# A change to a kernel

A Trainium2 kernel in raw Bass. Each change is traced through the code before it is run; then its result is given, and at the end why.

## The inputs

From the reference program:

~~~python
kernel_name = 'mk_seq_preln_d2_jaxref_r8_ac7c82'
~~~

The reference program's inputs, by name, type and shape:

~~~text
L0_attn_x: float32 [1, 2048, 128]
L0_attn_w_qkv: float32 [128, 384]
L0_attn_w_out: float32 [128, 128]
L0_ffn_base_w: float32 [128, 128]
L0_ffn_base_b: float32 [128]
L0_ffn_gate_w: float32 [10, 128]
L0_ffn_lora_A: float32 [8, 16, 128]
L0_ffn_lora_B: float32 [8, 128, 16]
L1_attn_ln_gamma: float32 [128]
L1_attn_ln_beta: float32 [128]
L1_attn_Wq: float32 [128, 1024]
L1_attn_Wk: float32 [128, 1024]
L1_attn_Wv: float32 [128, 1024]
L1_attn_Wo: float32 [1024, 128]
L1_ffn_w_gate: int32 [384, 128]
L1_ffn_w_up: int32 [384, 128]
L1_ffn_w_down: int32 [128, 384]
~~~

## The kernel

This version passes the check below. Parts that the changes do not touch are left out, as marked.

~~~python
from contextlib import ExitStack
import concourse.bass as bass
import numpy as np
from concourse import mybir
F32 = mybir.dt.float32
F16 = mybir.dt.float16
BF16 = mybir.dt.bfloat16
I32 = mybir.dt.int32
U16 = mybir.dt.uint16
ALU = mybir.AluOpType
ACT = mybir.ActivationFunctionType
AX = mybir.AxisListType
P = 128
T = 2048
NT = T // P
EPS = 1e-5
W0 = 32
H0 = 16
D0 = P // H0
G0 = 4
HG = H0 // G0
NB = T // (2 * W0)
SC0 = float(D0) ** -0.5
VW = HG * D0 + 1
NE, NTRUE, RANK = 10, 8, 16
NZ = NTRUE * RANK + NE
LORA_SCALE = 2.0
H1 = 16
D1 = 64
NP = H1 // 2
HALF = 1024
CENTRE = T // 2
TW = 2 * T - P
ROW_M = 64
ROW_A = 96
NA = 6
M_UNIT = 64.0
M_UNIT_TWICE = float(np.array([M_UNIT] * 2, np.float16).view(np.float32)[0])
NORM_OF = (0, 1, 3, 4)
HID = 384
NH = HID // P
WSCALE = 1.0 / 127.0
POOL_SUMS = [1, 2, 4, 5, 6, 8, 9, 10, 12, 13, 14]
DVE_SUMS = [3, 7, 11, 15]
ND = len(DVE_SUMS)
def bcast(ap, dim, n):
    a = ap.unsqueeze(dim)
    shape = list(a.shape)
    shape[dim] = n
    return a.broadcast_to(shape)
def prep_items():
    items = [("proj", i, c) for i in range(2) for c in range(T // 512)]
    items += [("value", c) for c in range(T // 512)]
    for h in range(2):
        items += [("max", h, t, c) for t in range(NT) for c in range(T // 512)]
        items.append(("mrow", h))
    return items
MAX_FROM = 7
SLOTS = 4
def main_schedule():
# ... lines 61 to 65 left out
    def room(k):
        J = k // SLOTS % NT
        if J == 0:
            return (0.6, 0.6, 0, 0)[k % SLOTS]
        return 0.5 if J - 1 in DVE_SUMS or J == 1 else 1
    first = MAX_FROM * SLOTS
    whole = sum(room(k) for k in range(first, len(slots)))
    at = upto = 0
# ... lines 74 to 77 left out
        at = to
    for q in range(2):
        base = q * NT * SLOTS
# ... lines 81 to 84 left out
def banked(item):
    return item[0] not in ("recip", "scale")
PREP = prep_items()
SCHED = main_schedule()
FLAT = [x for s in SCHED for x in s if banked(x)]
NPREP = len(PREP)
NMAIN = len(FLAT)
assert NPREP % 2 == 0 and NMAIN % 2 == 0
def numbered(s):
    g = sum(banked(x) for k in SCHED[:SLOTS * s] for x in k)
    out = []
    for k in SCHED[SLOTS * s:SLOTS * s + SLOTS]:
        out.append([])
        for x in k:
            out[-1].append((x, g))
            g += banked(x)
    return out
def build(nc, io):
    ctx = ExitStack()
    with ctx:
        def sb(name, shape, dt):
            return ctx.enter_context(nc.sbuf_tensor(name, shape, dt))
        def sem(name):
            return ctx.enter_context(nc.semaphore(name))
        ps = ctx.enter_context(nc.psum_tensor("ps", [P, 8, 512], F32))
# ... lines 110 to 115 left out
        QA = sb("QA", [P, 2, 2, T], F16)
        KA = sb("KA", [P, 2, 2, T], F16)
        QB = sb("QB", [P, 2, 2, T], F16)
        KL = sb("KL", [P, 2, 2, T], F16)
        KR = sb("KR", [P, 2, 2, T], F16)
        arena = sb("arena", [P, 16384], F32)
        A16 = arena[:, :].bitcast(F16)
        HI = A16[:, 0:4096].rearrange("p (i t) -> p i t", i=2)
        LO = A16[:, 4096:8192].rearrange("p (i t) -> p i t", i=2)
# ... lines 125 to 144 left out
        rec_row = nc.dram_tensor("rec_row", (2, HALF), F32, kind="Internal").ap()
# ... lines 146 to 151 left out
        qT = A16[:, 4160:4160 + 2 * T].rearrange("p (a t) -> p a t", a=2)
# ... lines 153 to 158 left out
        RK = KA[:, 0].rearrange("p h t -> p (h t)")
        RK2 = KA[:, 1].rearrange("p h t -> p (h t)").bitcast(F32)
        sub_s = R32[:, 0:1024].rearrange("p (a n) -> p a n", a=2)
        exp_s = R32[:, 1024:2048].rearrange("p (a n) -> p a n", a=2)
        pT = RK[:, 0:2048].rearrange("p (a c n) -> p a c n", a=2, c=2)
        qm = RK[:, 2048:4096].rearrange("p (c n) -> p c n", c=2)
        qm_lo = R32b[:, 0:1024].bitcast(F16).rearrange("p (c n) -> p c n", c=2)
        qm_hi = R32b[:, 1024:2048].bitcast(F16).rearrange("p (c n) -> p c n", c=2)
        om1 = RK2[:, 0:256]
        om = RK2[:, 256:768].rearrange("p (a n) -> p a n", a=2)
        oT = RK2[:, 768:896]
        mx0 = RK2[:, 896:904]
        rc0 = RK2[:, 904:912]
# ... lines 172 to 212 left out
        set_up = sem("set_up")
        qk0, qk0_hi, qk0_ev = sem("qk0"), sem("qk0_hi"), sem("qk0_ev")
        v0, v0_hi, v0_ev = sem("v0"), sem("v0_hi"), sem("v0_ev")
        qmh, qml, s0, m0, sub0, e0 = (sem(n) for n in ("qmh", "qml", "s0", "m0", "sub0", "e0"))
        t0, hi0, lo0, pv0, rc_s, om1_s, om0 = (sem(n) for n in ("t0", "hi0", "lo0", "pv0", "rc_s", "om1_s", "om0"))
        sel0, ot0, y0, x0 = (sem(n) for n in ("sel0", "ot0", "y0", "x0"))
# ... lines 219 to 242 left out
        MX = [ps[:, 6, :], ps[:, 7, :]]
        S1 = [ps[:, 2 * h:2 * h + 2, :].rearrange("p b n -> p (b n)") for h in range(2)]
        PV = ps[:, 4:6, :].rearrange("p b n -> p (b n)")
        def await_bank(eng, b0, g):
            eng.wait_ge(mx_free[g % 2], b0 + (g // 2 + 1))
        def await_items(eng, b0, g):
            eng.wait_ge(mx_free[0], b0 + (g // 2 + 2))
            eng.wait_ge(mx_free[1], b0 + ((g + 1) // 2 + 1))
        @block.sync
        def _(sp):
            def await_values(*pairs):
                counts = [settled(sp, v) for _, v in pairs]
                sp.wait_ge(init, 3)
                for (s_, _), v in zip(pairs, counts):
                    sp.wait_ge(s_, v)
            def items(b0, g):
                return (mx_free[0], b0 + (g // 2 + 2)), (mx_free[1], b0 + ((g + 1) // 2 + 1))
# ... lines 260 to 272 left out
            def load_w1(m):
                await_values((w1c, m * 2 + 1))
                sp.dma_start(w1[:, :, :], io["w1"][m]).then_inc(ldp, 16)
            def load_tables(m, a):
                if not isinstance(m, int):
                    await_values((qk_done, m * (4 * NT) + (2 - 4 * NT)), (ts_done, m * 2))
                for h in range(2):
                    sp.dma_start(KL[ROW_A:ROW_A + NA, a, h, :], io["alibi_l"][m, h]).then_inc(ldt, 16)
                    sp.dma_start(KR[ROW_A:ROW_A + NA, a, h, :], io["alibi_r"][m, h]).then_inc(ldt, 16)
                    sp.dma_start(diag[:, a, h, :, :], io["diag"][m, h]).then_inc(ldt, 16)
                sp.dma_start(slope[:, a, :], io["slope"][m]).then_inc(ldt, 16)
            def load_wo(m, a):
                sp.dma_start(wo1[:, a, :], io["wo1"][m]).then_inc(ldw, 16)
# ... lines 286 to 298 left out
            def tail(H, b0, g):
                await_values(*items(b0, g))
                for h in range(2):
                    sp.dma_start(den_c[:, h, :], den_sb[64 * h:64 * h + 1, :]).then_inc(den_dma, 16)
                await_values((rec_done, H + 1))
                for h in range(2):
                    sp.dma_start(rec_row[h].rearrange("(p i) -> p i", p=P), rec_c[:, h, :]).then_inc(row_dma, 16)
                await_values((row_dma, H * 32 + 32))
                for h in range(2):
                    sp.dma_start(rec_b[64 * h:64 * h + 64, :],
                                 rec_row[h:h + 1, :].broadcast_to([64, HALF])).then_inc(rb_dma, 16)
# ... lines 310 to 340 left out
        def _(pe):
            def transposes(k, src, bank0=0):
                for c in range(4):
                    pe.wait_ge(ln_x, 4 * NORM_OF[k] + c + 1)
                    for j in range(4):
                        last = nc.tensor.transpose(ps[:, bank0 + c, j * P:(j + 1) * P],
                                                   src[:, 4 * c + j, :], ident[:, :])
                    last.then_inc(tr, 1)
            def three_parts(out, a, b, start=True, stop=True):
                nc.tensor.matmul(out, a[0], b[0], start=start, stop=False)
                nc.tensor.matmul(out, a[1], b[0], start=False, stop=False)
                return nc.tensor.matmul(out, a[0], b[1], start=False, stop=stop)
# ... lines 353 to 367 left out
            wc = slice(2 * P, 3 * P)
            for g in range(NB // 4):
                if g >= 4:
                    pe.wait_ge(v0_ev, g - 3)
                for j in range(4):
                    b = 4 * g + j
                    win = [xp[:, 2 * W0 * b:2 * W0 * b + 3 * W0] for xp in (xT_hi, xT_lo)]
                    out = ps[:, g % 4, j * P:(j + 1) * P]
                    for blk in range(2):
                        o = ps[64 * blk:64 * blk + 64, g % 4, j * P:(j + 1) * P]
                        w = [v[:, W0 * blk:W0 * blk + 2 * W0] for v in win]
                        last = three_parts(o, w, (w0_hi[:, wc], w0_lo[:, wc]))
                last.then_inc(v0, 1)
            def attn0(k, on, a, first):
                if on[0]:
                    b = k
                    pe.wait_ge(qmh, b + 1)
                    pe.wait_ge(qml, b + 1)
                    if not first or a >= 2:
                        pe.wait_ge(sub0, b - 1)
                    bank = a % 2
                    nc.tensor.matmul(ps[:, bank, :], ident_b[:, :], mask0[:, 1 if (first and a == 0) else 0, :],
                                     start=True, stop=False, skip_group_check=True)
                    for blk in range(2):
                        col = b * (2 * W0) + W0 * blk
                        kh = kT[:, 0, bass.ds(col, 2 * W0)]
                        kl = kT[:, 1, bass.ds(col, 2 * W0)]
                        for g in range(G0):
                            o = ps[:, bank, g * P + 64 * blk:g * P + 64 * blk + 64]
                            qs = slice(blk * 512 + g * P, blk * 512 + g * P + P)
                            end = blk == 1 and g == G0 - 1
                            nc.tensor.matmul(o, qm_hi[:, bank, qs], kh, start=False, stop=False, skip_group_check=True)
                            nc.tensor.matmul(o, qm_lo[:, bank, qs], kh, start=False, stop=False, skip_group_check=True)
                            last = nc.tensor.matmul(o, qm_hi[:, bank, qs], kl, start=False, stop=end,
                                                    skip_group_check=True)
                    last.then_inc(s0, 1)
                if on[1]:
                    b = k - 1
                    par = (a + 1) % 2
                    pe.wait_ge(e0, b + 1)
                    if not first or a >= 3:
                        pe.wait_ge(lo0, b - 1)
                    for g in range(G0):
                        last = nc.tensor.transpose(ps[:, 2 + par, g * P:(g + 1) * P],
                                                   exp_s[:, par, g * P:(g + 1) * P], ident[:, :])
                    last.then_inc(t0, 1)
                if on[2]:
                    b = k - 2
                    par = a % 2
                    pe.wait_ge(lo0, b + 1)
                    if not first or a >= 4:
                        pe.wait_ge(om0, b - 1)
                    for g in range(G0):
                        o = ps[:, 4 + par, g * 2 * VW:(g + 1) * 2 * VW]
                        pp = [pT[:, par, i, g * P:(g + 1) * P] for i in range(2)]
                        if isinstance(b, int):
                            vv = [v[:, b, g, :, :] for v in (v_hi, v_lo)]
                        else:
                            vv = [v[:, bass.ds(b, 1), g, :, :] for v in (v_hi, v_lo)]
                        vv = [v.rearrange("p a w -> p (a w)") if isinstance(b, int)
                              else v.rearrange("p b a w -> p (b a w)") for v in vv]
                        last = three_parts(o, pp, vv)
                    last.then_inc(pv0, 1)
                if on[3]:
                    b = k - 3
                    par = (a + 1) % 2
                    pe.wait_ge(om0, b + 1)
                    if not (first and a == 3):
                        pe.wait_ge(ot0, b)
                    for blk in range(2):
                        last = nc.tensor.matmul(ps[:, 6, blk * W0:(blk + 1) * W0],
                                                om[:, par, blk * P:(blk + 1) * P], sel[:, :], start=True, stop=True)
                    last.then_inc(sel0, 1)
                if on[4] and a % 2 == 0:
                    tile = on[4][0]
                    pe.wait_ge(ot0, tile * 2 + 2)
                    if not on[4][1]:
                        pe.wait_ge(x0, tile)
                    nc.tensor.matmul(ps[:, 7, 0:P], oT[:, :], wo0[:, :], start=True, stop=True).then_inc(y0, 1)
# ... lines 447 to 472 left out
            def item(it_, a, b0, g, info):
                kind = it_[0]
                bank = MX[g % 2]
                if not banked(it_):
                    return
                if kind == "proj":
# ... lines 479 to 508 left out
                elif kind == "out":
                    if info["wo_load"] is not None:
                        pe.wait_ge(ldw, info["wo_load"] * 16 + 16)
                    pe.wait_ge(o_done, info["H"] + 1)
# ... lines 513 to 516 left out
            def scores(a, h, Q, J):
                key = slice(J * P, J * P + P)
                for n in range(2):
                    q0 = HALF * Q + 512 * n
                    S = S1[h]
# ... lines 522 to 529 left out
                    if right < 4:
                        last = nc.tensor.matmul(S[:, 512 * n + right * P:512 * n + 512], KL[:, a, h, key],
                                                QB[:, a, h, q0 + right * P:q0 + 512], start=False,
                                                stop=not on_diag, skip_group_check=True)
                    if on_diag:
                        d = 512 * n + right * P
# ... lines 536 to 539 left out
            def values(a, J, n):
                cs = slice(512 * n, 512 * n + 512)
                nc.tensor.matmul(PV[0:64, cs], V1[:, a, J, 0:64], Pr[:, 0, J % 2, cs],
                                 start=J == 0, stop=J == NT - 1)
                last = nc.tensor.matmul(PV[64:128, cs], V1[:, a, J, 64:128], Pr[:, 1, J % 2, cs],
                                        start=J == 0, stop=J == NT - 1)
                if n == 1:
                    last.then_inc(pv_done, 1)
            def tensor_main(it, a):
                n = it * 2 + a
                b0 = n * (NMAIN // 2) + NPREP // 2
                for s in range(2 * NT):
                    Q, J = divmod(s, NT)
                    H = it * 4 + (2 * a + Q)
                    G = H * NT + J
# ... lines 555 to 559 left out
                    info = {"m": n + 1, "H": H, "wo": (1 - a) if Q == 0 else a,
                            "wo_load": n if Q else None}
                    for h in range(2):
                        pe.wait_ge(exp_done, G * 2 + (h + 1))
# ... lines 564 to 592 left out
            b0 = (NPREP + NP * NMAIN) // 2
            info = {"H": 2 * NP, "wo": 1, "wo_load": None}
            for g, i_ in enumerate((("den", 0), ("den", 1), ("out", 0), ("out", 1))):
                item(i_, 0, b0, g, info)
# ... lines 597 to 620 left out
        def _(act):
            def norm(k):
                for c in range(4):
                    cs = slice(512 * c, 512 * c + 512)
                    act.wait_ge(ln_c, 4 * k + c + 1)
                    nc.scalar.activation(wide[:, cs], xc_view[:, cs], ACT.Square).then_inc(ln_sq, 1)
                act.wait_ge(ln_v, k + 1)
                nc.scalar.activation(stat[:, 4, :], stat[:, 3, :], ACT.Sqrt).then_inc(ln_sd, 1)
            xc_view = QA[:, 0].rearrange("p h t -> p (h t)").bitcast(F32)
            norm(0)
            for c in range(4):
                act.wait_ge(tr, c + 1)
                nc.scalar.copy(xT_hi[:, W0 + 512 * c:W0 + 512 * c + 512], ps[:, c, :]).then_inc(hi_ev, 1)
            for i in range(2):
                dst = (qT[:, 0, :], kT[:, 0, W0:])[i]
                for c in range(4):
                    act.wait_ge(qk0, 4 * i + c + 1)
                    nc.scalar.copy(dst[:, 512 * c:512 * c + 512], ps[:, 4 + c, :]).then_inc(qk0_hi, 1)
            act.wait_ge(init, 2)
            for g in range(NB // 4):
                act.wait_ge(v0, g + 1)
                for blk in range(2):
                    rows = slice(64 * blk, 64 * blk + 64)
                    src = ps[rows, g % 4, :].rearrange("p (b g w) -> p (b g) w", b=4, g=G0)
                    dst = v_hi[rows, 4 * g:4 * g + 4, :, blk, 0:HG * D0].rearrange("p b g w -> p (b g) w")
                    last = nc.scalar.copy(dst, src)
                last.then_inc(v0_hi, 1)
            def attn0(k, on, a, first):
                if on[0]:
                    b = k
                    act.wait_ge(sub0, b + 1)
                    if not first or a >= 2:
                        act.wait_ge(t0, b - 1)
                    nc.scalar.activation(exp_s[:, a % 2, :], sub_s[:, a % 2, :], ACT.Exp, scale=SC0).then_inc(e0, 1)
                if on[1]:
                    b = k - 1
                    par = (a + 1) % 2
                    act.wait_ge(t0, b + 1)
                    if not first or a >= 3:
                        act.wait_ge(pv0, b - 1)
                    nc.scalar.copy(pT[:, par, 0, :], ps[:, 2 + par, :]).then_inc(hi0, 1)
                if on[3]:
                    b = k - 3
                    par = (a + 1) % 2
                    act.wait_ge(sel0, b + 1)
                    tile, is_first = on[3]
                    if par == 0 and not is_first:
                        act.wait_ge(y0, tile)
                    nc.scalar.copy(oT[:, 64 * par:64 * par + 64], ps[:, 6, 0:64]).then_inc(ot0, 1)
            run_attn0(act, attn0)
            norm(1)
            for c in range(4):
                act.wait_ge(tr, 4 + c + 1)
                nc.scalar.copy(ffT[:, 512 * c:512 * c + 512], ps[:, c, :]).then_inc(tr_ev, 1)
            for c in range(8):
                act.wait_ge(z_mm, c + 1)
                nc.scalar.copy(z[:, 2 * c:2 * c + 2, :].rearrange("p t n -> p (t n)"),
                               ps[:, 4 + c % 4, 0:2 * NZ]).then_inc(z_ev, 1)
            act.wait_ge(r_exp_in, 1)
            nc.scalar.activation(rt[:, 1].rearrange("p t e -> p (t e)"), rt[:, 0].rearrange("p t e -> p (t e)"),
                                 ACT.Exp).then_inc(r_exp, 1)
            for c in range(4):
                act.wait_ge(zt_mm, c + 1)
                nc.scalar.copy(zwT[:, 512 * c:512 * c + 512], ps[:, c, :]).then_inc(zt_ev, 1)
            norm(2)
            norm(3)
# ... lines 687 to 690 left out
            def item(it_, a, g0, g, m):
                kind = it_[0]
                bank = MX[g % 2]
                if kind == "proj":
                    _, i, c = it_
                    act.wait_ge(mx_full, g0 + 1 + g)
                    if i == 0 and c == 0 and not (isinstance(m, int) and m == 0):
                        act.wait_ge(asm[0], m * 64)
                        act.wait_ge(asm[1], m * 64)
# ... lines 700 to 711 left out
            def scalar_main(it, a):
                n = it * 2 + a
                g0 = n * NMAIN + NPREP
                for s in range(2 * NT):
                    Q, J = divmod(s, NT)
                    H = it * 4 + (2 * a + Q)
                    G = H * NT + J
                    todo = numbered(s)
                    for h in range(2):
# ... lines 721 to 726 left out
                        else:
                            k = POOL_SUMS.index(max(old, 1))
                            act.wait_ge(sum_pool, Ho * (2 * len(POOL_SUMS)) + (2 * k + h + 3))
                        nc.scalar.activation(Pr[:, h, J % 2, :], S1[h], ACT.Exp).then_inc(exp_done, 1)
                        for i_, g in (todo[h] if h == 0 else todo[1] + todo[2] + todo[3]):
                            item(i_, 1 - a, g0, g, n + 1)
# ... lines 733 to 747 left out
            for u in range(4 * NH):
# ... lines 749 to 751 left out
                nc.scalar.activation(silu[:, u % 2, :], ps[:, 4 + 2 * (u % 2), :], ACT.Silu,
                                     scale=WSCALE).then_inc(silu_s, 1)
        @block.vector
        def _(dve):
            chain = [0]
            def link(ins):
                chain[0] += 1
                ins.then_inc(dv, 1)
                dve.wait_ge(dv, chain[0])
# ... lines 761 to 763 left out
            def norm(k, src, dst):
                link(nc.vector.reduce_sum(stat[:, 0, :], src, AX.X))
                link(nc.vector.tensor_scalar(stat[:, 1, :], stat[:, 0, :], -1.0 / P, None, ALU.mult))
                for c in range(4):
                    tc_ = slice(4 * c, 4 * c + 4)
                    nc.vector.tensor_tensor(xc[:, tc_, :], src[:, tc_, :], bcast(stat[:, 1, tc_], 2, P),
                                            ALU.add).then_inc(ln_c, 1)
                for c in range(4):
                    tc_ = slice(4 * c, 4 * c + 4)
                    dve.wait_ge(ln_sq, 4 * k + c + 1)
                    last = nc.vector.reduce_sum(stat[:, 2, tc_], xn[:, tc_, :], AX.X)
                link(last)
                nc.vector.tensor_scalar(stat[:, 3, :], stat[:, 2, :], 1.0 / P, EPS, ALU.mult,
                                        ALU.add).then_inc(ln_v, 1)
                dve.wait_ge(ln_sd, k + 1)
                link(nc.vector.reciprocal(stat[:, 5, :], stat[:, 4, :]))
                for c in range(4):
                    tc_ = slice(4 * c, 4 * c + 4)
                    nc.vector.tensor_tensor(dst[:, tc_, :], xc[:, tc_, :], bcast(stat[:, 5, tc_], 2, P),
                                            ALU.mult).then_inc(ln_x, 1)
            dve.wait_ge(ld0, 16 * LD0)
            norm(0, x[:, :, :], xn)
            link(nc.vector.tensor_copy(w0_hi[:, :], w0[:, :]))
            nc.vector.tensor_tensor(w0_lo[:, :], w0[:, :], w0_hi[:, :], ALU.subtract).then_inc(w_split, 2)
            for c in range(4):
                dve.wait_ge(hi_ev, c + 1)
                cols = slice(W0 + 512 * c, W0 + 512 * c + 512)
                nc.vector.tensor_tensor(xT_lo[:, cols], ps[:, c, :], xT_hi[:, cols], ALU.subtract).then_inc(tr_ev, 1)
            for i in range(2):
                hi = (qT[:, 0, :], kT[:, 0, W0:])[i]
                lo = (qT[:, 1, :], kT[:, 1, W0:])[i]
                for c in range(4):
                    dve.wait_ge(qk0_hi, 4 * i + c + 1)
                    cs = slice(512 * c, 512 * c + 512)
                    nc.vector.tensor_tensor(lo[:, cs], ps[:, 4 + c, :], hi[:, cs], ALU.subtract).then_inc(qk0_ev, 1)
            for g in range(NB // 4):
                dve.wait_ge(v0_hi, g + 1)
                for blk in range(2):
                    rows = slice(64 * blk, 64 * blk + 64)
                    src = ps[rows, g % 4, :].rearrange("p (b g w) -> p (b g) w", b=4, g=G0)
                    cut = lambda v: v[rows, 4 * g:4 * g + 4, :, blk, 0:HG * D0].rearrange("p b g w -> p (b g) w")
                    last = nc.vector.tensor_tensor(cut(v_lo), src, cut(v_hi), ALU.subtract)
                last.then_inc(v0_ev, 1)
            dve.wait_ge(qk0_ev, 8)
            dve.wait_ge(v0_ev, NB // 4)
            hm = hmask[:, :].rearrange("p (h q) -> p h q", h=H0)
            def attn0(k, on, a, first):
                if on[0]:
                    b = k
                    par = a % 2
                    if not first or a >= 2:
                        dve.wait_ge(s0, b - 1)
                    for blk in range(2):
                        q = qT[:, 0, bass.ds(b * (2 * W0) + W0 * blk, W0)]
                        last = nc.vector.tensor_tensor(
                            qm_hi[:, par, blk * 512:blk * 512 + 512].rearrange("p (h q) -> p h q", h=H0),
                            bcast(q, 1, H0), hm, ALU.mult)
                    last.then_inc(qmh, 1)
                    dve.wait_ge(s0, b + 1)
                    sc = ps[:, par, :].rearrange("p (n k) -> p n k", k=2 * W0)
                    if not (first and a == 0):
                        dve.wait_ge(sub0, b)
                    nc.vector.reduce_max(mx0, sc, AX.X).then_inc(m0, 1)
                    dve.wait_ge(m0, b + 1)
                    if not first or a >= 2:
                        dve.wait_ge(e0, b - 1)
                    nc.vector.tensor_tensor(sub_s[:, par, :].rearrange("p (n k) -> p n k", k=2 * W0), sc,
                                            bcast(mx0, 2, 2 * W0), ALU.subtract).then_inc(sub0, 1)
                if on[1]:
                    b = k - 1
                    par = (a + 1) % 2
                    dve.wait_ge(hi0, b + 1)
                    if not first or a >= 3:
                        dve.wait_ge(pv0, b - 1)
                    nc.vector.tensor_tensor(pT[:, par, 1, :], ps[:, 2 + par, :], pT[:, par, 0, :],
                                            ALU.subtract).then_inc(lo0, 1)
                if on[2]:
                    b = k - 2
                    par = a % 2
                    dve.wait_ge(pv0, b + 1)
                    o = ps[:, 4 + par, 0:G0 * 2 * VW].rearrange("p (g a w) -> p a g w", g=G0, a=2)
                    if not (first and a == 2):
                        dve.wait_ge(om0, b)
                    rc = rc0.rearrange("p (a g) -> p a g", a=2)
                    nc.vector.reciprocal(rc, o[:, :, :, VW - 1]).then_inc(rc_s, 1)
                    t3 = om1.rearrange("p (a g w) -> p (a g) w", a=2, g=G0)
                    for blk in range(2):
                        last = nc.vector.tensor_tensor(t3[:, G0 * blk:G0 * blk + G0, :], o[:, blk, :, 0:VW - 1],
                                                       bcast(gmask[:, :], 1, G0), ALU.mult)
                    last.then_inc(om1_s, 1)
                    dve.wait_ge(rc_s, b + 1)
                    dve.wait_ge(om1_s, b + 1)
                    if not first or a >= 4:
                        dve.wait_ge(sel0, b - 1)
                    nc.vector.tensor_tensor(om[:, par, :].rearrange("p (n w) -> p n w", n=2 * G0), t3,
                                            bcast(rc0, 2, HG * D0), ALU.mult).then_inc(om0, 1)
                if on[4] and a % 2 == 0:
                    tile, _ = on[4]
                    dve.wait_ge(y0, tile + 1)
                    xt = x[:, bass.ds(tile, 1), :].rearrange("p a d -> p (a d)")
                    nc.vector.tensor_tensor(xt, ps[:, 7, 0:P], xt, ALU.add).then_inc(x0, 1)
            run_attn0(dve, attn0)
            dve.wait_ge(x0, NT)
            norm(1, x[:, :, :], xn)
            dve.wait_ge(z_ev, 8)
            dve.wait_ge(ldc, 16 * 6)
            lg = z[:, :, NTRUE * RANK:NZ]
            link(nc.vector.reduce_max(rs[:, 0, :], lg, AX.X))
            nc.vector.tensor_tensor(rt[:, 0], lg, bcast(rs[:, 0, :], 2, NE), ALU.subtract).then_inc(r_exp_in, 1)
            dve.wait_ge(r_exp, 1)
            cur = rt[:, 1]
            for r in range(2):
                link(nc.vector.reduce_max(rs[:, 1, :], cur, AX.X))
                link(nc.vector.tensor_tensor(rt[:, 2], cur, bcast(rs[:, 1, :], 2, NE), ALU.is_equal))
                link(nc.vector.tensor_tensor(rt[:, 3], rt[:, 2], bcast(rank10[:, :], 1, NT), ALU.mult))
                link(nc.vector.reduce_max(rs[:, 2, :], rt[:, 3], AX.X))
                link(nc.vector.tensor_tensor(rt[:, 4 + r], rt[:, 3], bcast(rs[:, 2, :], 2, NE), ALU.is_equal))
                if r == 0:
                    link(nc.vector.tensor_tensor(rt[:, 6], cur, rt[:, 4], ALU.subtract))
                    link(nc.vector.tensor_tensor(rt[:, 7], rt[:, 6], rt[:, 4], ALU.subtract))
                    cur = rt[:, 7]
            link(nc.vector.tensor_tensor(rt[:, 2], rt[:, 4], rt[:, 5], ALU.add))
            link(nc.vector.tensor_tensor(rt[:, 3], rt[:, 2], rt[:, 1], ALU.mult))
            link(nc.vector.reduce_sum(rs[:, 3, :], rt[:, 3, :, 0:NTRUE], AX.X))
            link(nc.vector.tensor_scalar(rs[:, 4, :], rs[:, 3, :], 0.0, None, ALU.is_equal))
            link(nc.vector.tensor_tensor(rs[:, 5, :], rs[:, 3, :], rs[:, 4, :], ALU.add))
            link(nc.vector.reciprocal(rs[:, 6, :], rs[:, 5, :]))
            link(nc.vector.tensor_scalar(rs[:, 7, :], rs[:, 6, :], LORA_SCALE, None, ALU.mult))
            link(nc.vector.tensor_tensor(rt[:, 6], rt[:, 3], bcast(rs[:, 7, :], 2, NE), ALU.mult))
            for t8 in range(2):
                ts_ = slice(8 * t8, 8 * t8 + 8)
                last = nc.vector.tensor_tensor(
                    zw[:, ts_, :].rearrange("p t (e r) -> p t e r", e=NTRUE),
                    z[:, ts_, 0:NTRUE * RANK].rearrange("p t (e r) -> p t e r", e=NTRUE),
                    bcast(rt[:, 6, ts_, 0:NTRUE], 3, RANK), ALU.mult)
            link(last)
            nc.vector.tensor_tensor(xc, x[:, :, :], bcast(bias0[:, :], 1, NT), ALU.add).then_inc(zw_s, 1)
            dve.wait_ge(zw_s, 1)
            for c in range(4):
# ... lines 903 to 910 left out
            for c in range(4):
                dve.wait_ge(tr, 8 + c + 1)
                cs = slice(512 * c, 512 * c + 512)
                nc.vector.tensor_scalar(ffT[:, cs], ps[:, c, :], gb[:, 0:1], gb[:, 1:2], ALU.mult,
                                        ALU.add).then_inc(gbt, 1)
                dve.wait_ge(hi_ev, 4 + c + 1)
# ... lines 917 to 919 left out
            def scale_distances(a, m, b0, h, g):
                await_items(dve, b0, g - 1)
                dve.wait_ge(ldc, 16 * 6)
                dve.wait_ge(ldt, m * 112 + 112)
                nc.vector.tensor_scalar(dist_h[:, :], dist[:, :], slope[:, a, h:h + 1], None,
                                        ALU.mult).then_inc(ts_done, 1)
                scaled = settled(dve, m * 2 + (h + 1))
                dve.wait_ge(ldc, 16 * 6)
                dve.wait_ge(ts_done, scaled)
            def maxima_done(m, b0, h, g, parts):
                await_items(dve, b0, g)
                nc.vector.reduce_max(nm[:, 0, h, :], mx2[:, h, :, 0:parts], AX.X).then_inc(nm1, 1)
                dve.wait_ge(nm1, m * 2 + (h + 1))
                nc.vector.tensor_scalar(nm[:, 1, h, :], nm[:, 0, h, :], -1.0 / M_UNIT, None,
                                        ALU.mult).then_inc(nm_done, 1)
            def item(it_, a, g0, b0, g, m, H, yhalf):
                kind = it_[0]
                bank = MX[g % 2]
                if kind == "proj":
# ... lines 939 to 941 left out
                    nc.vector.scalar_tensor_tensor(out=LO[:, i, cs], in0=bank, scalar=0.125 if i == 0 else 1.0,
                                                   in1=HI[:, i, cs], op0=ALU.mult,
                                                   op1=ALU.subtract).then_inc(mx_free[g % 2], 1)
                elif kind == "max":
# ... lines 946 to 952 left out
                    nc.vector.tensor_tensor_reduce(
                        out=junk[:, g % 2, :], in0=bank, in1=dist_h[:, c0:c0 + 512], scale=1.0, scalar=-3.0e38,
                        op0=ALU.add, op1=ALU.max, accum_out=mx2[:, h, tt, c:c + 1]).then_inc(mx_free[g % 2], 1)
                    if tt == NT - 1 and c == 3:
                        maxima_done(m, b0, h, g, 4)
                elif kind == "mrow":
# ... lines 959 to 961 left out
                    nc.vector.tensor_tensor(QB[rows, a, h, :].rearrange("p (t q) -> p t q", t=NT),
                                            bcast(bank[rows, 0:P], 1, NT), bcast(bmask[rows, :], 2, P),
                                            ALU.mult).then_inc(mx_free[g % 2], 1)
                elif kind == "recip":
                    dve.wait_ge(den_dma, H * 32 + 32)
                    nc.vector.reciprocal(rec_c[:, :, :], den_c[:, :, :]).then_inc(rec_done, 1)
                elif kind == "scale":
                    dve.wait_ge(rb_dma, H * 32 + 32)
                    dve.wait_ge(pv_evac, H + 1)
                    nc.vector.tensor_tensor(o_nrm[:, :], o_raw[:, :], rec_b[:, :], ALU.mult).then_inc(o_done, 1)
                elif kind == "out":
                    dve.wait_ge(mx_full, g0 + 1 + g)
# ... lines 974 to 988 left out
            def combine(H, h):
                dve.wait_ge(sum_pool, H * (2 * len(POOL_SUMS)) + (2 * len(POOL_SUMS) + 2))
                dve.wait_ge(sum_dve, H * (2 * ND) + (4 * ND))
                nc.vector.tensor_tensor(accD[:, h, :], accD[:, h, :], accP[:, h, :], ALU.add).then_inc(comb_done, 1)
            def vector_main(it, a):
# ... lines 994 to 996 left out
                for s in range(2 * NT):
                    Q, J = divmod(s, NT)
                    H = it * 4 + (2 * a + Q)
# ... lines 1000 to 1008 left out
            for g, i_ in enumerate(PREP):
                if i_[0] != "max":
                    item(i_, 0, 0, 0, g, 0, 0, 0)
                elif i_[3] == 0:
# ... lines 1013 to 1017 left out
                    for u in range(2):
                        c0 = T - P - P * tt + 1024 * u
                        bank0 = 4 * (tt % 2) + 2 * u
                        nc.vector.tensor_tensor_reduce(
                            out=(QA, KA)[tt % 2][:, 1, u, :].bitcast(F32),
                            in0=ps[:, bank0:bank0 + 2, :].rearrange("p b n -> p (b n)"),
                            in1=dist_h[:, c0:c0 + 1024], scale=1.0, scalar=-3.0e38,
                            op0=ALU.add, op1=ALU.max, accum_out=mx2[:, h, tt, u:u + 1]).then_inc(mx_free[u], 2)
                    if tt == NT - 1:
# ... lines 1027 to 1034 left out
            for h in range(2):
                combine(2 * NP - 1, h)
            for i_, g in ((("recip",), 0), (("scale",), 0), (("out", 0), 2), (("out", 1), 3)):
                item(i_, 0, g0, g0 // 2, g, 0, 2 * NP, 1)
            for c in range(4):
# ... lines 1040 to 1054 left out
            for c in range(4):
                for k in range(NH):
                    u = NH * c + k
                    dve.wait_ge(silu_s, u + 1)
                    nc.vector.scalar_tensor_tensor(out=hid[:, k, 512 * c:512 * c + 512],
                                                   in0=ps[:, 5 + 2 * (u % 2), :], scalar=WSCALE,
                                                   in1=silu[:, u % 2, :], op0=ALU.mult, op1=ALU.mult).then_inc(h_s, 1)
                if c:
                    residual(dve, nc, c - 1, ps, x, dn_mm, x4_s)
            residual(dve, nc, 3, ps, x, dn_mm, x4_s)
        @block.gpsimd
        def _(pool):
            nc.gpsimd.memset(xT_hi[:, 0:W0], 0.0)
            nc.gpsimd.memset(kT[:, :, 0:W0], 0.0)
            nc.gpsimd.memset(xT_lo[:, 0:W0], 0.0).then_inc(init, 1)
            pool.wait_ge(init, 1)
            nc.gpsimd.memset(v_hi.rearrange("p b g a w -> p (b g a w)"), 0.0)
            nc.gpsimd.memset(v_lo.rearrange("p b g a w -> p (b g a w)"), 0.0).then_inc(xb_s, 1)
            pool.wait_ge(xb_s, 1)
            nc.gpsimd.memset(v_hi[0:64, :, :, 0, VW - 1], 1.0).then_inc(xb_s, 1)
            pool.wait_ge(xb_s, 2)
            nc.gpsimd.memset(v_hi[64:128, :, :, 1, VW - 1], 1.0).then_inc(init, 1)
            pool.wait_ge(init, 2)
            hm = hmask[:, :].rearrange("p (h q) -> p h q", h=H0)
            pool.wait_ge(ld0, 16 * LD0)
            pool.wait_ge(qk0_ev, 4)
            def attn0(k, on, a, first):
                if on[0]:
                    b = k
                    par = a % 2
                    if not first or a >= 2:
                        pool.wait_ge(s0, b - 1)
                    for blk in range(2):
                        q = qT[:, 1, bass.ds(b * (2 * W0) + W0 * blk, W0)]
                        last = nc.gpsimd.tensor_tensor(
                            qm_lo[:, par, blk * 512:blk * 512 + 512].rearrange("p (h q) -> p h q", h=H0),
                            bcast(q, 1, H0), hm, ALU.mult)
                    last.then_inc(qml, 1)
            run_attn0(pool, attn0)
            flat = lambda K, rows: K[rows, :, :, :].rearrange("p a h t -> p (a h t)").bitcast(F32)
            pool.wait_ge(qml, NB)
            for K in (KL, KR):
                nc.gpsimd.memset(flat(K, slice(64, 128)), 0.0).then_inc(set_up, 1)
            pool.wait_ge(set_up, 2)
            for K in (KL, KR):
                nc.gpsimd.memset(flat(K, slice(ROW_M, ROW_M + NT)), M_UNIT_TWICE).then_inc(set_up, 1)
            pool.wait_ge(set_up, 4)
            pool.wait_ge(pv0, NB)
            nc.gpsimd.memset(arena[:, 12288:16384], 1.0)
            nc.gpsimd.memset(wo1[:, :, :], 0.0)
            nc.gpsimd.memset(ones1[:, :], 1.0)
            nc.gpsimd.memset(o_raw[:, :], 0.0).then_inc(pv_evac, 1)
            pool.wait_ge(pv_evac, 1)
            pool.wait_ge(f_mm, 4)
            nc.gpsimd.memset(flat(QB, slice(64, 128)), 0.0).then_inc(init, 1)
            pool.wait_ge(init, 3)
            def split(m):
                loaded = settled(pool, m * 16 + 16)
                pool.wait_ge(w1c, 1)
                pool.wait_ge(ldp, loaded)
                nc.gpsimd.tensor_copy(w1_hi[:, :, :], w1[:, :, :]).then_inc(w1s, 1)
                pool.wait_ge(w1s, m * 2 + 1)
                nc.gpsimd.tensor_tensor(w1_lo[:, :, :], w1[:, :, :], w1_hi[:, :, :], ALU.subtract).then_inc(w1s, 1)
                pool.wait_ge(w1s, m * 2 + 2)
                nc.gpsimd.memset(tick[:, :], 0.0).then_inc(w1c, 2)
            def pool_main(it, a):
                n = it * 2 + a
                await_items(pool, n * (NMAIN // 2) + NPREP // 2, -1)
                split(n + 1)
                for Q in range(2):
                    H = it * 4 + (2 * a + Q)
                    for k, J in enumerate(POOL_SUMS):
                        for h in range(2):
                            pool.wait_ge(exp_done, (H * NT + J) * 2 + (h + 3))
                            own = H * (2 * len(POOL_SUMS))
                            if k == 0:
                                pool.wait_ge(comb_done, H * 2 + (h + 1))
                                nc.gpsimd.tensor_tensor(accP[:, h, :], Pr[:, h, 0, :], Pr[:, h, 1, :],
                                                        ALU.add).then_inc(sum_pool, 1)
                            else:
                                pool.wait_ge(sum_pool, own + (2 * k + h + 1))
                                nc.gpsimd.tensor_tensor(accP[:, h, :], accP[:, h, :], Pr[:, h, J % 2, :],
                                                        ALU.add).then_inc(sum_pool, 1)
            nc.gpsimd.memset(tick[:, :], 0.0).then_inc(qk_done, 1)
            pool.wait_ge(qk_done, 1)
            for s_, v in ((pv_done, 2), (sum_pool, 2), (sum_dve, 2 * ND - 2), (mx_free[0], 1), (mx_free[1], 1),
                          (w1c, 1)):
                nc.gpsimd.memset(tick[:, :], 0.0).then_inc(s_, v)
                pool.wait_ge(s_, v)
            split(0)
            nc.gpsimd.memset(Pr[:, :, 1, :], 1.0).then_inc(set_up, 1)
            pool.wait_ge(set_up, 5)
            pool.wait_ge(tr, 12)
            nc.gpsimd.memset(wide[:, :], 0.0).then_inc(init, 1)
            pool.wait_ge(init, 4)
            nc.gpsimd.memset(tick[:, :], 0.0).then_inc(exp_done, 2)
            pool.wait_ge(exp_done, 2)
            with pool.Fori(0, NP // 2) as it:
                for a in range(2):
                    pool_main(it, a)
def settled(eng, value):
    if not isinstance(value, int):
        eng.compute_val(value)
    return value
def down(pe, nc, c, ps, hid, wd, h_s, dn_mm):
    pe.wait_ge(h_s, NH * (c + 1))
    for j in range(4):
        t = 4 * c + j
        for k in range(NH):
            last = nc.tensor.matmul(ps[:, c, j * P:(j + 1) * P], hid[:, k, t * P:(t + 1) * P], wd[:, k, :],
                                    start=k == 0, stop=k == NH - 1)
    last.then_inc(dn_mm, 1)
def residual(dve, nc, c, ps, x, dn_mm, x4_s):
    dve.wait_ge(dn_mm, c + 1)
    xs = x[:, 4 * c:4 * c + 4, :].rearrange("p t d -> p (t d)")
    nc.vector.scalar_tensor_tensor(out=xs, in0=ps[:, c, :], scalar=WSCALE, in1=xs, op0=ALU.mult,
                                   op1=ALU.add).then_inc(x4_s, 1)
def run_attn0(eng, step):
    last = 3
    steady = 6
    def on(k, base=None):
        flags = []
        for j in range(5):
            b = k - min(j, 3)
            live = 0 <= b < NB
            if base is not None:
                live = True
            if live and j >= 3:
                tile = b // 2 if base is None else base + (b // 2)
                flags.append((tile, base is None and tile == 0))
            else:
                flags.append(live)
        return flags
    for k in range(steady):
        step(k, on(k), k, True)
    n = (NB - steady) // 2
    with eng.Fori(0, n) as i:
        for s in range(2):
            flags = on(steady + s, i)
            step(i * 2 + (steady + s), flags, (steady + s), False)
    for k in range(NB, NB + last):
        step(k, on(k), k, False)
def constants():
    c = {}
    c["ident"] = np.eye(P, dtype=np.float32)
    c["ident_b"] = bf16_bits(np.eye(P, dtype=np.float32))
    d = np.arange(P)
    c["hmask"] = np.repeat((d[:, None] // D0 == np.arange(H0)[None, :]), W0, axis=1).astype(np.float16)
    c["gmask"] = (d[:, None] // W0 == np.arange(HG * D0)[None, :] // D0).astype(np.float32)
    c["sel"] = (d[:, None] % W0 == np.arange(W0)[None, :]).astype(np.float32)
    ti, tj = (d % W0)[:, None], np.arange(2 * W0)[None, :]
    band = (tj >= ti + 1) & (tj <= ti + W0)
    first = band & (tj >= W0)
    mask = np.zeros((P, 2, G0, 2, 2 * W0), np.float32)
    mask[:, :] = np.where(band, 0.0, -1e30)[:, None, None, None, :]
    mask[:, 1, :, 0, :] = np.where(first, 0.0, -1e30)[:, None, :]
    c["mask0"] = bf16_bits(mask.reshape(P, 2, 512))
    c["rank10"] = np.tile(NE - np.arange(NE, dtype=np.float32), (P, 1))
    col = np.arange(TW)
    c["dist"] = (-np.abs(d[:, None] - col[None, :] + (T - P))).astype(np.float16)
    c["relu_w"] = np.maximum(d[None, :] - d[:, None], 0).astype(np.float16)
    bm = np.zeros((P, NT), np.float32)
    bm[ROW_M:ROW_M + NT] = np.eye(NT)
    c["bmask"] = bm
    n_seq = np.arange(H1, 0, -1).astype(np.float32)
    slopes = (np.float32(2.0) ** (np.float32(-8.0) / n_seq)).astype(np.float32).astype(np.float64)
    def parts(v, n):
        out = []
        for _ in range(n):
            p = v.astype(np.float16).astype(np.float64)
            out.append(p)
            v = v - p
        return np.stack(out)
    pos = np.arange(T) - CENTRE
    rows = np.zeros((NA, T))
    rows[0:3] = pos / 1024.0
    rows[3:6] = 1.0
    c["pos_rows"] = rows.astype(np.float16)
    left = np.zeros((H1, NA, T))
    for h in range(H1):
        left[h, 0:3] = parts(-slopes[h:h + 1] * 1024.0, 3)
        left[h, 3:6] = parts(slopes[h] * pos, 3)
    pad = lambda a: np.concatenate([a, a[:1]])
    c["alibi_l"] = pad(left.reshape(NP, 2, NA, T)).astype(np.float16)
    c["alibi_r"] = pad(-left.reshape(NP, 2, NA, T)).astype(np.float16)
    dg = np.zeros((H1, P, 2, P))
    for h in range(H1):
        for i, p in enumerate(parts(-2.0 * slopes[h:h + 1], 2)):
            dg[h, :, i, :] = np.eye(P) * p
    c["diag"] = pad(dg.reshape(NP, 2, P, 2, P)).astype(np.float16)
    c["slope"] = pad(np.tile(slopes.astype(np.float32).reshape(NP, 1, 2), (1, P, 1)))
    return c
def bf16_bits(a):
    return (np.ascontiguousarray(a, np.float32).view(np.uint32) >> 16).astype(np.uint16)
# ... lines 1249 to 1263 left out
def kernel(**inputs):
    import concourse.bacc as _bacc
    from concourse.bass_utils import run_bass_kernel_spmd as _run
    nc = _bacc.Bacc("TRN2", target_bir_lowering=False, num_devices=1)
    arrays = layout({k: np.asarray(a) for k, a in inputs.items()})
    arrays.update(constants())
    io = {n: nc.dram_tensor(f"in_{n}", a.shape, mybir.dt.from_np(a.dtype), kind="ExternalInput").ap()
          for n, a in arrays.items()}
    io["out"] = nc.dram_tensor("out", (1, T, P), F32, kind="ExternalOutput").ap()
    build(nc, io)
    r = _run(nc, [{f"in_{n}": a for n, a in arrays.items()}], core_ids=[0])
    return r.results[0]["out"]
~~~

## The check

Each version is built for the chip and then run in the instruction-level simulator with its race detector on. The run must end, and the outputs must be finite and agree with the reference within bounds. A version can fail by a data race, a semaphore race, a deadlock, NaN or inf, wrong values, a read of memory that it has not written, or a refusal by the build. The simulator fills memory that was never written with NaN and refuses most reads of bytes that still belong to an earlier tile. The race detector takes semaphore waits and drains, with what follows from them, as order. Queue order serves between TensorE's matmuls and transposes, except in the row-tile case below; on another engine it does not order a compute instruction's write after an earlier compute instruction's read, whatever the distance. It also counts as data races, when nothing orders them, two engines on one PSUM bank and 32-partition quadrant, reads included; two matmuls from different row tiles of one tiling mode into one bank and quadrant; and two Pool instructions in which different Q7 cores both read or both write the same 16 partitions, the cores being counted from each operand's start partition. A wait on an engine's compute instruction covers its earlier compute instructions. Most reads of SBUF or PSUM bytes last written under another tensor's name are refused, padding included.

## Change 1, to the kernel above

~~~diff
--- before.py
+++ after.py
@@ -646,12 +646,6 @@
                     last = nc.scalar.copy(dst, src)
                 last.then_inc(v0_hi, 1)
             def attn0(k, on, a, first):
-                if on[0]:
-                    b = k
-                    act.wait_ge(sub0, b + 1)
-                    if not first or a >= 2:
-                        act.wait_ge(t0, b - 1)
-                    nc.scalar.activation(exp_s[:, a % 2, :], sub_s[:, a % 2, :], ACT.Exp, scale=SC0).then_inc(e0, 1)
                 if on[1]:
                     b = k - 1
                     par = (a + 1) % 2
@@ -659,6 +653,12 @@
                     if not first or a >= 3:
                         act.wait_ge(pv0, b - 1)
                     nc.scalar.copy(pT[:, par, 0, :], ps[:, 2 + par, :]).then_inc(hi0, 1)
+                if on[0]:
+                    b = k
+                    act.wait_ge(sub0, b + 1)
+                    if not first or a >= 2:
+                        act.wait_ge(t0, b - 1)
+                    nc.scalar.activation(exp_s[:, a % 2, :], sub_s[:, a % 2, :], ACT.Exp, scale=SC0).then_inc(e0, 1)
                 if on[3]:
                     b = k - 3
                     par = (a + 1) % 2
@@ -807,18 +807,17 @@
             dve.wait_ge(qk0_ev, 8)
             dve.wait_ge(v0_ev, NB // 4)
             hm = hmask[:, :].rearrange("p (h q) -> p h q", h=H0)
+            def mask_q(b, par):
+                for blk in range(2):
+                    q = qT[:, 0, bass.ds(b * (2 * W0) + W0 * blk, W0)]
+                    last = nc.vector.tensor_tensor(
+                        qm_hi[:, par, blk * 512:blk * 512 + 512].rearrange("p (h q) -> p h q", h=H0),
+                        bcast(q, 1, H0), hm, ALU.mult)
+                last.then_inc(qmh, 1)
             def attn0(k, on, a, first):
                 if on[0]:
                     b = k
                     par = a % 2
-                    if not first or a >= 2:
-                        dve.wait_ge(s0, b - 1)
-                    for blk in range(2):
-                        q = qT[:, 0, bass.ds(b * (2 * W0) + W0 * blk, W0)]
-                        last = nc.vector.tensor_tensor(
-                            qm_hi[:, par, blk * 512:blk * 512 + 512].rearrange("p (h q) -> p h q", h=H0),
-                            bcast(q, 1, H0), hm, ALU.mult)
-                    last.then_inc(qmh, 1)
                     dve.wait_ge(s0, b + 1)
                     sc = ps[:, par, :].rearrange("p (n k) -> p n k", k=2 * W0)
                     if not (first and a == 0):
@@ -829,6 +828,8 @@
                         dve.wait_ge(e0, b - 1)
                     nc.vector.tensor_tensor(sub_s[:, par, :].rearrange("p (n k) -> p n k", k=2 * W0), sc,
                                             bcast(mx0, 2, 2 * W0), ALU.subtract).then_inc(sub0, 1)
+                if on[5]:
+                    mask_q(k + 1, (a + 1) % 2)
                 if on[1]:
                     b = k - 1
                     par = (a + 1) % 2
@@ -851,17 +852,12 @@
                         last = nc.vector.tensor_tensor(t3[:, G0 * blk:G0 * blk + G0, :], o[:, blk, :, 0:VW - 1],
                                                        bcast(gmask[:, :], 1, G0), ALU.mult)
                     last.then_inc(om1_s, 1)
-                    dve.wait_ge(rc_s, b + 1)
-                    dve.wait_ge(om1_s, b + 1)
-                    if not first or a >= 4:
-                        dve.wait_ge(sel0, b - 1)
-                    nc.vector.tensor_tensor(om[:, par, :].rearrange("p (n w) -> p n w", n=2 * G0), t3,
-                                            bcast(rc0, 2, HG * D0), ALU.mult).then_inc(om0, 1)
                 if on[4] and a % 2 == 0:
                     tile, _ = on[4]
                     dve.wait_ge(y0, tile + 1)
                     xt = x[:, bass.ds(tile, 1), :].rearrange("p a d -> p (a d)")
                     nc.vector.tensor_tensor(xt, ps[:, 7, 0:P], xt, ALU.add).then_inc(x0, 1)
+            mask_q(0, 0)
             run_attn0(dve, attn0)
             dve.wait_ge(x0, NT)
             norm(1, x[:, :, :], xn)
@@ -1078,21 +1074,31 @@
             hm = hmask[:, :].rearrange("p (h q) -> p h q", h=H0)
             pool.wait_ge(ld0, 16 * LD0)
             pool.wait_ge(qk0_ev, 4)
+            def mask_q(b, par):
+                for blk in range(2):
+                    q = qT[:, 1, bass.ds(b * (2 * W0) + W0 * blk, W0)]
+                    last = nc.gpsimd.tensor_tensor(
+                        qm_lo[:, par, blk * 512:blk * 512 + 512].rearrange("p (h q) -> p h q", h=H0),
+                        bcast(q, 1, H0), hm, ALU.mult)
+                last.then_inc(qml, 1)
             def attn0(k, on, a, first):
-                if on[0]:
-                    b = k
-                    par = a % 2
-                    if not first or a >= 2:
-                        pool.wait_ge(s0, b - 1)
-                    for blk in range(2):
-                        q = qT[:, 1, bass.ds(b * (2 * W0) + W0 * blk, W0)]
-                        last = nc.gpsimd.tensor_tensor(
-                            qm_lo[:, par, blk * 512:blk * 512 + 512].rearrange("p (h q) -> p h q", h=H0),
-                            bcast(q, 1, H0), hm, ALU.mult)
-                    last.then_inc(qml, 1)
+                if on[5]:
+                    if not first or a >= 1:
+                        pool.wait_ge(s0, k)
+                    mask_q(k + 1, (a + 1) % 2)
+                if on[2]:
+                    b = k - 2
+                    pool.wait_ge(rc_s, b + 1)
+                    pool.wait_ge(om1_s, b + 1)
+                    if not first or a >= 4:
+                        pool.wait_ge(sel0, b - 1)
+                    nc.gpsimd.tensor_tensor(om[:, a % 2, :].rearrange("p (n w) -> p n w", n=2 * G0),
+                                            om1.rearrange("p (n w) -> p n w", n=2 * G0),
+                                            bcast(rc0, 2, HG * D0), ALU.mult).then_inc(om0, 1)
+            mask_q(0, 0)
             run_attn0(pool, attn0)
             flat = lambda K, rows: K[rows, :, :, :].rearrange("p a h t -> p (a h t)").bitcast(F32)
-            pool.wait_ge(qml, NB)
+            pool.wait_ge(om0, NB)
             for K in (KL, KR):
                 nc.gpsimd.memset(flat(K, slice(64, 128)), 0.0).then_inc(set_up, 1)
             pool.wait_ge(set_up, 2)
@@ -1184,15 +1190,16 @@
                 flags.append((tile, base is None and tile == 0))
             else:
                 flags.append(live)
+        flags.append(base is not None or k + 1 < NB)
         return flags
     for k in range(steady):
         step(k, on(k), k, True)
-    n = (NB - steady) // 2
+    n = (NB - steady) // 2 - 1
     with eng.Fori(0, n) as i:
         for s in range(2):
             flags = on(steady + s, i)
             step(i * 2 + (steady + s), flags, (steady + s), False)
-    for k in range(NB, NB + last):
+    for k in range(NB - 2, NB + last):
         step(k, on(k), k, False)
 def constants():
     c = {}
~~~

### Trace

1. Hunks in order.
 - ACT `attn0`: the `on[0]` Exp (exp_s, `e0`) moves behind the `on[1]` copy (pT half 0, `hi0`).
 - DVE: `mask_q` (qm_hi, `qmh`) replaces the masking at the head of `on[0]`. It now runs one block ahead under `on[5]` after `sub0`, with a call `mask_q(0, 0)` in front, and the wait `s0 >= b - 1` goes.
 - DVE `on[2]`: the product into `om` goes, with waits on `rc_s`, `om1_s`, `sel0` and the `om0` increment.
 - Pool: masking (qm_lo, `qml`) runs one block ahead, and Pool takes over the `om` product. The wait before the KL/KR memsets becomes `om0 >= NB`.
 - `run_attn0`: flag 5 added, one loop trip fewer, static tail from `NB - 2`.

2. Trip counts. NB = 2048/64 = 32 and steady = 6. `n = 13 - 1 = 12`, so the loop covers k = 6..29 and the tail covers 30..34. Every k from 0 to 34 runs once. `on[5]` is true for k = 0..30: the static formula gives k + 1 < 32, and the loop always sets it. With `mask_q(0, 0)` that is 32 masks, so `qmh` and `qml` end at 32. In the tail a = k, so parity holds. At k = 30, b = 27 gives tile 13; the loop's k = 28 gave 1 + 11 = 12. No tile is skipped. PE's `isinstance(b, int)` branch serves k = 30, 31.

3. Can DVE's early mask overwrite qm_hi while PE reads it? At step k it writes parity (k+1)%2, last read by the scores of block k-1. Earlier in the step stands `dve.wait_ge(s0, b + 1)`, that is k+1 score groups done, and the needed count is k. At k = 0 parity 1 is fresh. At k = 30 the wait is 31 against a need of 30. The removed wait is subsumed, since `on[0]` is live wherever `on[5]` is.

4. Pool's qm_lo: `pool.wait_ge(s0, k)` before mask k+1 means blocks 0..k-1 are scored. At a = 1, s0 >= 1 guards parity 0 for block 2. At a = 0, parity 1 has no earlier user in this phase. The source `qT[:, 1]` is complete by `qk0_ev >= 4`, and hmask by `ld0`; both waits precede `mask_q(0, 0)`. DVE's call likewise follows its waits for `qk0_ev` 8 and `v0_ev`, so PE's wait for `qmh` >= 1 still orders its first write of bank 0 behind the value evacuations.

5. Legality of the new Pool product. `om[:, a % 2, :]` is 256 fp32, seen as 8 x 32. `om1` is 256 fp32, also 8 x 32, and rc0 has 8 values broadcast over HG*D0 = 32. All are views of KA in SBUF, as before, so the rule that GpSimd cannot touch PSUM is kept. All operands start at one partition, so each Q7 core stays within its own 16 partitions. DVE wrote om1 in the order (a g w), which the 8 x 32 view repeats; rc0 is filled as (a g). The values are the same.

6. Does Pool read om1 and rc0 in time, and does DVE wait before refilling them? Pool waits `rc_s >= b + 1` and `om1_s >= b + 1`. DVE for the next block keeps `dve.wait_ge(om0, b)` ahead of `nc.vector.reciprocal(rc, ...)`. Block 5: Pool waits for 6 of each; DVE's refill for block 6 waits om0 >= 6, which is Pool's product of block 5. Block 0 is exempt and has no predecessor. Both rc0 and om1 are written after that wait, so both are covered.

7. Write of `om` parity over PE's read: om block b replaces b-2, and `sel0 >= b - 1` shows the selection of b-2 done. At a = 4, b = 2 the wait is 1. For a = 2, 3 the parities are fresh.

8. PSUM banks 4 and 5: PE's `pe.wait_ge(om0, b - 1)` used to rest on DVE's own product. Now om0 = b-1 is Pool's product of block b-2, issued after `om1_s >= b - 1`. That increment sits on DVE's last PSUM read of the block, the reciprocal being earlier. The bank is released only after both readers finish.

9. ACT reordering. Exp keeps `sub0 >= b + 1` and `t0 >= b - 1`, and the copy keeps `t0`, `pv0`. exp_s block b replaces b-2, whose transposes t0 = b-1 covers. DVE reads banks 2 and 3 only after `hi0`. No hazard appears from swapping the two.

10. Is there a waiting cycle? At step k:
 - PE scores need qmh and qml at k+1, made in step k-1.
 - PE transposes need e0 >= k, made by ACT in step k-1, whose Exp waits on sub0 >= k from DVE step k-1.
 - ACT's copy needs t0 >= k from PE step k, and its Exp needs sub0 >= k+1 from DVE step k, which needs s0 >= k+1 and e0 >= k-1.
 - DVE `on[1]` needs hi0 >= k, which ACT now gives ahead of its Exp.
 - PE values need lo0 >= k-1 from DVE step k-1. DVE `on[2]` needs pv0 >= k-1 from PE step k and om0 >= k-2 from Pool step k-1.
 - PE selection needs om0 >= k-2, Pool step k-1, which needs om1_s >= k-2 from DVE step k-1.
 - DVE's `y0` needs PE step k after ACT's `ot0`, which needs that selection.
Every dependency points to an earlier step or an earlier place in the same step. At k = 0 PE needs only the two preludes. At k = 34 PE needs om0 = 32 from Pool step 33, and that comes. No cycle.

11. After the phase: does Pool's late work meet a reuse of KA, KL or KR? `om0 >= 32` is Pool's last product, and its chain through om1_s, pv0, lo0, t0 and e0 covers all scores and softmax reads, stronger than `qml >= NB`. DVE leaves by `x0 >= NT`, which follows y0, ot0, sel0 and om0, so Pool's last reads of om1 are ordered too. R32 and R32b are defined in unprinted lines; the stronger wait leaves nothing resting on them.

12. Semaphores: `om0` is raised by Pool alone and once per block, `rc_s` and `om1_s` by DVE alone, and each ends at 32. `pool.wait_ge(s0, k)` in the loop uses 2i + 6 and 2i + 7, expressions like those waited on before, and the mask column is linear in i as before. No wait can be met by a different increment.

13. Weighing. The riskiest new access is Pool's read of om1/rc0 against DVE's refill, closed by `dve.wait_ge(om0, b)`. Second is qm_hi without its own wait, closed by `dve.wait_ge(s0, b + 1)`. No fault is found on the printed lines, so the forecast is that the version passes.

Verdict before the run: it passes the check (chance of passing: 91 in 100).

### Result

The version passed the check.

## Why change 1 passed

A near version failed with a data race:

~~~text
RaceCondition: Serialization hazard (Pool instruction with Q7 core 4 writing SBUF partitions 64-79 then Pool instruction with Q7 core 0 writing SBUF partitions 64-79): the earlier instruction is Pool instruction #108 and engine Pool is only synchronized with Pool instructions through #107 when the current instruction issues; two Q7 cores both reading, or both writing, the same 16 SBUF partitions at the same time can corrupt data and hang the Pool engine (seen on trn2 hardware). Make the Pool engine wait for the earlier instruction's completion before it issues the current one.
Earlier instruction:
[cut]
~~~

From that version to this one:

~~~diff
--- before.py
+++ after.py
@@ -1099,5 +1099,5 @@
             run_attn0(pool, attn0)
             flat = lambda K, rows: K[rows, :, :, :].rearrange("p a h t -> p (a h t)").bitcast(F32)
-            pool.wait_ge(qml, NB)
+            pool.wait_ge(om0, NB)
             for K in (KL, KR):
                 nc.gpsimd.memset(flat(K, slice(64, 128)), 0.0).then_inc(set_up, 1)
~~~

The place most at risk is the seam after `run_attn0(pool, attn0)`. The change makes the `om` product Pool's last instruction of the phase. It starts at partition 0 and spans 128 partitions, so core 4 writes partitions 64-79. The next Pool instruction, the memset of `flat(K, slice(64, 128))`, starts at partition 64, so core 0 writes them. The bytes differ (KA against KL/KR). The rule, from the message and the stated check, is that two Q7 cores must not both write the same 16 partitions in two Pool instructions unless a wait or an explicit drain between them covers the earlier instruction's completion. The Trainium skill likewise says that consecutive Pool instructions are not a barrier between the cores.

The near version kept `pool.wait_ge(qml, NB)`. The 32nd `qml` comes from the mask at k = 30, while products still follow at k = 30 to 33, so that wait does not cover the last one. The message names core 4, then core 0, on 64-79, with #108 unsynchronized. #108 is likely block 31's product: its wait `om1_s >= 32` follows DVE's `om0 >= 31`, which fits "through #107".

`pool.wait_ge(om0, NB)` waits for that product. In the kernel before the change the masking was Pool's last work in the phase, so `qml` sufficed. The two memsets share a start partition.

On a chip. No chip run of this version is shown, and a pass in the simulator leaves that open.

The trace in hindsight. Step 11 decided the case in part: it picked the right line, "stronger than `qml >= NB`", but justified it by reuse of KA, KL or KR and by reads on other engines. The danger was between two Pool instructions, whatever bytes they touch. Step 5, "each Q7 core stays within its own 16 partitions", holds for the product and its own operands, and was not carried on to the memset starting at partition 64. The recounted numbers hold: 12 trips, k = 6..29, 32 masks, `om0` ending at 32. Step 11 left R32 and R32b to unprinted lines. The run settles for the checker the waiting cycle of step 10 and the ordering in steps 3 to 9.

To carry over. When work moves onto Pool, find which Pool instruction is now last before one whose operands start at a different partition, and check that a wait covers that instruction's own completion, even where the buffers differ.
